# A change to a kernel

A Trainium2 kernel in raw Bass. Each change is traced through the code before it is run; then its result is given, and at the end why.

## The inputs

The reference program's inputs, by name, type and shape:

~~~text
x: float32 [16, 128, 256]
fside_S2_0: float32 [128]
ctx_2048: float32 [16, 128, 256]
L0_attn_W_Q: float32 [16, 256, 128]
L0_attn_b_Q: float32 [16, 128]
L0_attn_W_K: float32 [16, 256, 128]
L0_attn_b_K: float32 [16, 128]
L0_attn_W_V: float32 [16, 256, 128]
L0_attn_b_V: float32 [16, 128]
L0_attn_W_O: float32 [16, 128, 256]
L0_attn_b_O: float32 [256]
L0_xattn_k: float32 [16, 256]
L0_ffn_gate_w: float32 [16, 256]
L0_ffn_expert_gate_up: float32 [16, 352, 256]
L0_ffn_expert_down: float32 [16, 256, 176]
L0_ffn_shared_gate_up: float32 [1408, 256]
L0_ffn_shared_down: float32 [256, 704]
L0_ffn_shared_gate_vec: float32 [1, 256]
~~~

## The kernel

This version passes the check below. Parts that the changes do not touch are left out, as marked.

~~~python
import numpy as np
import concourse.bass as bass
from concourse import mybir
from contextlib import ExitStack
F32 = mybir.dt.float32
F32R = mybir.dt.float32r
ALU = mybir.AluOpType
ACT = mybir.ActivationFunctionType
AX = mybir.AxisListType
BATCH, SEQ, D = 16, 128, 256
HEADS, DH = 16, 128
PAIRS = HEADS // 2
GB = 4
GROUPS = BATCH // GB
GT = GB * SEQ
CH = D // 128
# ... lines 17 to 22 left out
W_AT = [p % WRING for p in range(PAIRS)]
# ... lines 24 to 28 left out
EXPERTS, TOPK, INTER, SHARED = 16, 4, 176, 704
# ... lines 30 to 32 left out
SLAST = SHARED - 128 * (SCH - 1)
LG = EXPERTS + 2
TOKENS = BATCH * SEQ
# ... lines 36 to 43 stand in the diff
LAST_SUMS = [(SLOTS + i) % SUMS for i in range(SUMS)]
CROSS_AT = 130724
POOL_KV = 12
SUM_ORDER = (3, 0, 1, 2)
TURNS = ((0, True), (1, True), (0, False), (2, True), (3, True), (1, False))
TURN_AT = (2, 2, 0, 1, 0, 1)
# ... lines 50 to 52 left out
def gus_part(q):
    return slice(q * SBLK * 128 // PARTS, (q + 1) * SBLK * 128 // PARTS)
def gus_parts(i):
    return -(-min(2 * i + 2, SBLK) * PARTS // SBLK)
# ... lines 57 to 62 left out
def shared_bank(k, i):
    return (i + (SLOTS if k == GROUPS - 1 else 0)) % 2
def comb_at(nth, j):
# ... lines 66 to 76 stand in the diff
    with ExitStack() as ctx:
        def sb(name, shape, dt=F32, c=ctx):
            return c.enter_context(nc.sbuf_tensor(name, shape, dt))
        def bank(name):
            return ctx.enter_context(nc.psum_tensor(name, [128, 512], F32))
        def sem(name):
            return ctx.enter_context(nc.semaphore(name))
        banks = [bank(f"bank{i}") for i in range(8)]
        x = sb("x", [128, BATCH, D])
        ident = sb("ident", [128, 128])
# ... lines 87 to 102 left out
        at = 3 * EXPERTS + 2
        token_id = route[:, at:at + BATCH]
        spare_id = route[:, at + BATCH:at + BATCH + 1]
        diag = sb("diag", [128, 128], BF16)
        slot_e = sb("slot_e", [128, 128])
        match = sb("match", [128, 2, TOPK])
        found = sb("found", [128, SLOTS])
        token_at = sb("token_at", [128, SLOTS], U32)
# ... lines 111 to 113 left out
        topf = sb("topf", [128, GB, 8])
# ... lines 115 to 120 left out
        dest = sb("dest", [128, BATCH * TOPK], U32)
        expw = sb("expw", [128, BATCH, TOPK + 1])
        wsum = sb("wsum", [128, BATCH])
        weight = sb("weight", [128, BATCH, TOPK])
# ... lines 125 to 128 left out
        before = sb("before", [128, EXPERTS])
        skipped = sb("skipped", [128, EXPERTS])
        slot = sb("slot", [128, 2])
        table = sb("table", [2, 128], I32)
# ... lines 133 to 157 left out
        zeros = sb("zeros", [128, 4, XW], c=tctx)
# ... lines 159 to 172 left out
        xn = sb("xn", [128, GB, D], c=xctx)
# ... lines 174 to 188 left out
        gctx = ExitStack()
# ... lines 190 to 198 left out
        gctx = ExitStack()
        ysb = [sb(f"ysb{i}", [128, D], c=gctx) for i in range(YBUFS)]
        eh = [sb(f"eh{i}", [128, 256], c=gctx) for i in range(2)]
        eht = [sb(f"eht{i}", [128, 128], c=gctx) for i in range(2)]
        rest_hi = [sb(f"rest_hi{i}", [128, 128], F32R, gctx) for i in range(2)]
        rest_lo = [sb(f"rest_lo{i}", [128, 128], F32R, gctx) for i in range(2)]
        gctx.close()
# ... lines 206 to 213 stand in the diff
        xe_hi = [sb(f"xe_hi{i}", [128, CH, 128], F32R, gctx) for i in range(2)]
        xe_lo = [sb(f"xe_lo{i}", [128, CH, 128], F32R, gctx) for i in range(2)]
        gctx.close()
        again = sb("again", [128, GB, D], c=ectx)
        gctx = ExitStack()
        gue_raw = sb("gue_raw", [128, EXPERTS, CH, 2 * INTER], c=gctx)
        gctx.close()
        gctx = ExitStack()
        ys = [sb(f"ys{j}", [128, SUMS, GB, D], c=gctx) for j in range(GROUPS)]
        gctx.close()
# ... lines 224 to 273 left out
        vt_ready = sem("vt_ready")
# ... lines 275 to 287 left out
        gus_loaded = [sem(f"gus_loaded{q}") for q in range(PARTS)]
# ... lines 289 to 296 left out
        zero_ready = sem("zero_ready")
# ... lines 298 to 303 stand in the diff
        logit_ready = sem("logit_ready")
        logit_taken = sem("logit_taken")
        top_done = sem("top_done")
        run_zero = sem("run_zero")
# ... lines 308 to 319 left out
        sg_done = sem("sg_done")
# ... lines 321 to 327 stand in the diff
        es_done = sem("es_done")
# ... lines 329 to 335 left out
        ey_ready = sem("ey_ready")
        ey_taken = sem("ey_taken")
        comb_done = sem("comb_done")
        stored = sem("stored")
        scattered = [sem(f"scattered{g}") for g in range(GROUPS)]
        xe_loaded = [sem(f"xe_loaded{i}") for i in range(4)]
        y_stored = [sem(f"y_stored{i}") for i in range(SUMS)]
        diag_ready, spread, spread_taken, matched, id_ready = [sem(n) for n in ("diag_ready", "spread", "spread_taken", "matched", "id_ready")]
        ys_loaded = [[sem(f"ys_loaded{i}_{j}") for j in range(GROUPS)] for i in range(SUMS)]
# ... lines 345 to 356 left out
        def _(sp):
            sp.dma_start(x[:, 0:GB, :], x_in[:, 0:GB, :]).then_inc(x_in_sem[0], 16)
            sp.dma_start(ident[:], ident_in).then_inc(ident_loaded, 16)
            def keep_wo(q):
                at = W_AT[q]
                sp.wait_ge(wo_hi_done, q + 1)
                sp.wait_ge(wo_lo_done, q + 1)
                sp.dma_start(wo_dram[q, 0], wo_hi[:, at].bitcast(F32)).then_inc(w_stored[at], 16)
                sp.dma_start(wo_dram[q, 1], wo_lo[:, at].bitcast(F32)).then_inc(w_stored[at], 16)
            def load_wo(q):
                at = W_AT[q]
                sp.dma_start(wo_hi[:, at].bitcast(F32), wo_dram[q, 0]).then_inc(w_loaded[at], 16)
                sp.dma_start(wo_lo[:, at].bitcast(F32), wo_dram[q, 1]).then_inc(w_loaded[at], 16)
# ... lines 370 to 373 left out
                sp.dma_start(w_dram[p, 1], w_lo[:, W_AT[p]].bitcast(F32)).then_inc(w_stored[W_AT[p]], 16)
# ... lines 375 to 381 stand in the diff
                    if n >= 2:
# ... lines 383 to 411 left out
                if p > 1:
# ... lines 413 to 419 stand in the diff
                for p in range(PAIRS):
                    at = W_AT[p]
                    if g == 1 and W_NTH[p] == 0:
                        sp.wait_ge(w_stored[at], 64 * W_USES[at])
# ... lines 424 to 428 left out
                    sp.dma_start(w_hi[:, at].bitcast(F32), w_dram[p, 0]).then_inc(w_loaded[at], 16)
                    sp.dma_start(w_lo[:, at].bitcast(F32), w_dram[p, 1]).then_inc(w_loaded[at], 16)
# ... lines 431 to 434 left out
                    if g == 2 and p < SUMS:
                        rows = sums_dram[p].rearrange("(n p) d -> p n d", p=128)
                        sp.dma_start(rows, zeros[:, 0, 0:D].unsqueeze(1).to_broadcast([128, TOKENS // 128 + 1, D])).then_inc(sums_zero, 16)
# ... lines 438 to 447 left out
            sp.wait_ge(scattered[GROUPS - 3], 16 * GB * TOPK)
# ... lines 449 to 452 left out
            for g in range(2, GROUPS):
                sp.wait_ge(zero_filled[g], 16 * PARTS)
# ... lines 455 to 459 left out
            sp.dma_start(dne[:], down_in).then_inc(down_loaded, 16)
# ... lines 461 to 474 stand in the diff
                sp.wait_ge(y_stored[i], 16 * len(range(i, SLOTS, SUMS)))
                for j in SUM_ORDER:
                    rows = sums_dram[i][j * GT:(j + 1) * GT, :]
                    sp.dma_start(ys[j][:, i], rows.rearrange("(b p) d -> p b d", b=GB)).then_inc(ys_loaded[i][j], 16)
            for j in (0, 3, 1, 2):
                if j < GROUPS - 1:
                    sp.wait_ge(comb_done, comb_at(SUMS - 1, j))
# ... lines 482 to 488 left out
        def _(pe):
            pe.wait_ge(ident_loaded, 16)
            for _ in range(14):
                nc.tensor.matmul(banks[7][:, 0:128], ident[:], ident[:], start=True, stop=True)
# ... lines 493 to 499 left out
            def token_turn(n):
                g, routed = TURNS[n]
                if routed:
                    pe.wait_ge(xh_ready, GB * (g + 1))
                else:
# ... lines 505 to 512 stand in the diff
                hi, lo = th[TURN_AT[n]], tl[TURN_AT[n]]
                pe.wait_ge(tl_done, CH * (n + 1))
# ... lines 515 to 698 left out
            def step(g, p, live, first):
# ... lines 700 to 731 left out
                if live(3):
                    r = (p - 3) % PAIRS
                    at = W_AT[(p - 1) % PAIRS]
# ... lines 735 to 758 left out
                if live(1):
# ... lines 760 to 763 left out
                    for b in range(GB):
                        t = slice(b * SEQ, (b + 1) * SEQ)
                        for i in range(2):
                            for h in range(2):
                                rows = slice(64 * h, 64 * h + 64)
# ... lines 769 to 782 left out
                for i, col in enumerate((QE, QO, KE, KO)):
                    if live(0):
# ... lines 785 to 788 left out
                        if not first and i == 0:
                            at = W_AT[p]
# ... lines 791 to 813 left out
            def shared_down(k, i):
# ... lines 815 to 821 left out
                if i == 0 and k == GROUPS - 1:
                    pe.wait_ge(ey_taken, SLOTS)
                for b in (0, 2, 1, 3):
                    rows = slice(0, 128)
                    if i == SCH - 1:
                        rows = slice(128 - SLAST, 128) if b < 2 else slice(0, SLAST)
                    last = nc.tensor.matmul(banks[6 + b // 2][:, (b % 2) * D:(b % 2 + 1) * D],
# ... lines 829 to 842 stand in the diff
                    pe.wait_ge(eh_done, s - 1)
                product3(banks[2 + s % 2][:, 0:2 * INTER],
                         [(xe_hi[s % 2][:, c, :], xe_lo[s % 2][:, c, :],
# ... lines 846 to 848 left out
            def slot_turn(s):
# ... lines 850 to 853 left out
                nc.tensor.transpose(banks[4 + s % 2][:, 0:128], eh[s % 2][:, 0:128], ident[:])
                nc.tensor.transpose(banks[4 + s % 2][:, 128:256], eh[s % 2][:, 128:256],
                                    ident[:]).then_inc(eht_ready, 1)
            def slot_down(s, e):
                pe.wait_ge(eht_taken, s + 1)
                if s >= 2:
                    pe.wait_ge(ey_taken, s - 1)
# ... lines 861 to 929 left out
            nc.tensor.transpose(banks[1][0:2, 256:384], slot[:], ident[:]).then_inc(slot_turned, 1)
            pe.wait_ge(diag_ready, 1)
            nc.tensor.matmul(banks[1][:, 384:512], count[:, 1, :], diag[:], start=True, stop=True,
                             skip_group_check=True).then_inc(spread, 1)
# ... lines 934 to 942 stand in the diff
            pe.wait_ge(down_loaded, 3 * 16)
# ... lines 944 to 946 left out
            for s in range(SLOTS + 2):
                if s < SLOTS:
# ... lines 949 to 956 stand in the diff
                    shared_gate(GROUPS - 1, 0)
                if 1 <= s <= SLOTS:
                    slot_turn(s - 1)
                if s == SLOTS:
# ... lines 961 to 965 left out
        def _(act):
            def split_hi(n):
# ... lines 968 to 972 left out
                nc.scalar.copy(w_hi[:, W_AT[p], n % CH, :], raw[n % 2][:]).then_inc(w_hi_done, 1)
            def out_hi(q):
# ... lines 975 to 981 left out
                nc.scalar.copy(wo_hi[:, W_AT[q]], wo_raw[:, 2 * r:2 * r + 2, :]).then_inc(wo_hi_done, 1)
            def route_exp(g):
                bs = slice(g * GB, (g + 1) * GB)
# ... lines 985 to 992 left out
            def gus_high(q):
                act.wait_ge(gus_loaded[q], 16)
                nc.scalar.copy(gus_hi[:, :, gus_part(q)], gus_raw[:, :, gus_part(q)]).then_inc(gus_hi_done, 1)
# ... lines 996 to 1005 left out
            def take_turned(dst, h, ready, taken):
                for c in range(CH):
                    act.wait_ge(ready, 2 * h + c + 1)
                    nc.scalar.copy(dst[:, c * GB:(c + 1) * GB, :],
                                   banks[c][:].rearrange("p (b t) -> p b t", b=GB)).then_inc(taken, 1)
            def tokens_high(n):
                for c in range(CH):
                    act.wait_ge(tt_ready, CH * n + c + 1)
# ... lines 1014 to 1017 left out
                        act.wait_ge(logit_ready, 3)
# ... lines 1019 to 1024 stand in the diff
                    nc.scalar.copy(gate_hi[:], gate[:]).then_inc(gate_hi_done, 1)
# ... lines 1026 to 1030 left out
            def step(g, p, live, first):
# ... lines 1032 to 1057 left out
                if live(2):
                    for i in range(4):
# ... lines 1060 to 1069 left out
                        if i < 2:
# ... lines 1071 to 1073 left out
                            nc.scalar.copy(prob_t[h][:], pt_bank[:].rearrange("p (b n) -> p b n", b=GB)).then_inc(pt_taken, 1)
# ... lines 1075 to 1081 left out
                        if i == 2 and p == 3 and g > 0 and live(0):
                            take_turned(v_t, g - 1, vt_ready, vt_taken)
                        if i >= 2:
# ... lines 1085 to 1087 left out
                            nc.scalar.copy(z_hi[h][:], prob_t[h][:]).then_inc(z_hi_done, 1)
                        if i == 2 and live(1) and order == (1, 0):
                            take_values(0)
                if g == GROUPS and p == 0:
                    tokens_high(2)
# ... lines 1093 to 1098 stand in the diff
                    exps(0)
                    exps(1)
                if first and p < PAIRS - 1:
                    split_hi(2 * p + 2)
                    split_hi(2 * p + 3)
# ... lines 1104 to 1109 stand in the diff
                    root((g - 1) * GB, g * GB)
            attention(step)
            def expert_high(lo, hi):
                for e in range(lo, hi):
# ... lines 1114 to 1116 left out
                    nc.scalar.copy(gue_hi[:, e], gue_raw[:, e]).then_inc(gue_hi_done, 1)
            root(BATCH - GB, BATCH)
            shared_silu(0, 2)
            take_turned(v_t, GROUPS - 1, vt_ready, vt_taken)
# ... lines 1121 to 1127 left out
            expert_high(4, EARLY)
            root(BATCH - GB, BATCH)
# ... lines 1130 to 1135 stand in the diff
            expert_high(EARLY + 2, EARLY + 4)
            shared_silu(1, 5)
            tokens_high(5)
            expert_high(EARLY + 4, EXPERTS)
            def rest_high(part):
                e = slice(part * GB, (part + 1) * GB)
                if part == 0:
                    act.wait_ge(down_loaded, 3 * 16)
                    act.wait_ge(tt_ready, CH * len(TURNS))
                act.wait_ge(dnp_lo_done, part)
                nc.scalar.copy(again[0:64].bitcast(F32R), dnp[0:64, e].bitcast(F32))
                nc.scalar.copy(dnp[64:128, e], dnp[64:128, e].bitcast(F32)).then_inc(dnp_hi_done, 1)
            for i in range(SCH):
                shared_silu(2, i)
                if i < PARTS_DOWN:
# ... lines 1151 to 1160 stand in the diff
                    act.wait_ge(hm_done, 3 * SCH)
                else:
                    act.wait_ge(eh_done, s - 1)
                nc.scalar.activation(sg[(s + 1) % 2][:, 0:INTER], banks[2 + s % 2][:, 0:INTER], ACT.Silu).then_inc(es_done, 1)
            def slot_turned_take(s):
                act.wait_ge(eht_ready, s + 1)
                if s >= 2:
# ... lines 1168 to 1182 stand in the diff
        def _(pool):
            nc.gpsimd.memset(zeros[:], 0.0).then_inc(zero_ready, 1)
            def z_low(g, p, live):
                s = g * PAIRS + p
                for h in range(2):
                    pool.wait_ge(z_hi_done, s * 2 - 4 + h + 1)
                    nc.gpsimd.tensor_tensor(z_lo[h][:], prob_t[h][:], z_hi[h][:].bitcast(F32),
                                            ALU.subtract).then_inc(z_lo_done, 1)
            def core_step(g, p, live, first):
# ... lines 1192 to 1194 left out
                for m in range(2):
# ... lines 1196 to 1200 left out
                    if m == 0 and live(1):
                        pool.wait_ge(rtotal_ready, s * 2 - 1)
                        nc.gpsimd.tensor_tensor(prob[0][:], prob[0][:],
                                                rtotal[:, 0, :].unsqueeze(2).to_broadcast([128, GB, SEQ]),
                                                ALU.mult).then_inc(prob_ready[0], 1)
                        pool.wait_ge(prob_ready[0], s)
                if p == 1 and live(0):
# ... lines 1208 to 1210 left out
                    nc.gpsimd.tensor_tensor(xg, xg, bo[:].unsqueeze(1).to_broadcast([128, GB, D]),
                                            ALU.add).then_inc(bo_added, 1)
                    pool.wait_ge(bo_added, g + 1)
            def pool_rot(m, s):
                nc.gpsimd.tensor_tensor(rot[m][1][:], turn[m][1], turn[m][2], ALU.add).then_inc(rot_pool, 1)
# ... lines 1216 to 1226 stand in the diff
                for j in range(2):
                    pool.wait_ge(skip_taken, 2 * h + j + 1)
                    xs = x[:, h * GB + 2 * j:h * GB + 2 * j + 2, :]
                    nc.gpsimd.tensor_tensor(xs, xs, vcs[:, 2 * j:2 * j + 2, :], ALU.add).then_inc(skip_added, 1)
            def cross_kv(h, f):
# ... lines 1232 to 1241 left out
                nc.gpsimd.tensor_tensor(kv[f % 4][:], c_t[:, :, ch].unsqueeze(3).to_broadcast(wide),
                                        v_t[:, :, ch].unsqueeze(2).to_broadcast(wide), ALU.mult).then_inc(kv_ready, 1)
# ... lines 1244 to 1273 left out
        def _(dve):
# ... lines 1275 to 1309 left out
            def normalise(dst, b, done):
                nc.vector.tensor_scalar(dst, x[:, b, :], mv[:, b, 0:1], rstd[:, b:b + 1],
                                        ALU.subtract, ALU.mult).then_inc(done, 1)
            token_stats(0, GB)
            def split_lo(n):
                dve.wait_ge(w_hi_done, n + 1)
                at = W_AT[n // CH]
# ... lines 1317 to 1323 left out
            def step(g, p, live, first):
# ... lines 1325 to 1371 left out
                for m in range(2):
                    t = turn[m]
                    if live(0):
# ... lines 1375 to 1377 left out
                        nc.vector.tensor_tensor(rot[m][0][:], t[0], t[3], ALU.subtract).then_inc(rot_dve, 1)
                if live(1):
                    dve.wait_ge(rtotal_ready, s * 2)
                    nc.vector.tensor_tensor(prob[1][:], prob[1][:],
                                            rtotal[:, 1, :].unsqueeze(2).to_broadcast([128, GB, SEQ]),
                                            ALU.mult).then_inc(prob_ready[1], 1)
# ... lines 1384 to 1396 left out
            def cross_head(h):
# ... lines 1398 to 1403 stand in the diff
                dve.wait_ge(skip_loaded, 2 * 16)
# ... lines 1405 to 1408 left out
                nc.vector.scalar_tensor_tensor(vcs[:], xn[:], skip[:], ctxg[:], ALU.mult, ALU.mult).then_inc(vcs_ready, 1)
            def cross_skip(h, j, o):
                dve.wait_ge(skip_summed, 2 * h + j + 1)
                b = slice(2 * j, 2 * j + 2)
                nc.vector.tensor_tensor(vcs[:, b, :], o[:].rearrange("p (b n) -> p b n", b=2),
                                        ctxg[:, b, :], ALU.mult).then_inc(skip_taken, 1)
            def cross_mult(h, f, o):
# ... lines 1416 to 1421 left out
                nc.vector.tensor_tensor(zc[f % 2][:], o[:].rearrange("p (n j i) -> p n j i", j=RANKS, i=RANKS),
                                        c_t[:, :, ch].unsqueeze(2).to_broadcast(wide), ALU.mult).then_inc(y_taken, 1)
            def late_kv(f):
# ... lines 1425 to 1427 left out
                nc.vector.tensor_tensor(kv[f % 4][:], c_t[:, :, ch].unsqueeze(3).to_broadcast(wide),
                                        v_t[:, :, ch].unsqueeze(2).to_broadcast(wide), ALU.mult).then_inc(kv_late, 1)
# ... lines 1430 to 1435 left out
            def cross_add(h):
                dve.wait_ge(skip_added, 2 * (h + 1))
                for j in range(2):
                    dve.wait_ge(back_ready, 2 * h + j + 1)
                    xs = x[:, h * GB + 2 * j:h * GB + 2 * j + 2, :]
                    nc.vector.tensor_tensor(xs, banks[j][:].rearrange("p (b n) -> p b n", b=2), xs,
                                            ALU.add).then_inc(back_added, 1)
            def tokens_low(n):
                at = TURN_AT[n]
                for c in range(CH):
                    dve.wait_ge(th_done, CH * n + c + 1)
                    nc.vector.tensor_tensor(tl[at][:, c, :], banks[c][:], th[at][:, c, :].bitcast(F32),
                                            ALU.subtract).then_inc(tl_done, 1)
# ... lines 1449 to 1453 left out
            def logits_take(g, bank):
                bs = slice(g * GB, (g + 1) * GB)
                dve.wait_ge(logit_ready, g + 1)
                nc.vector.tensor_copy(logit[:, bs, :], bank[:, 0:GB * LG].rearrange("p (b e) -> p b e", b=GB)).then_inc(logit_taken, 1)
            def route_choose(g):
                bs = slice(g * GB, (g + 1) * GB)
# ... lines 1460 to 1463 left out
                for b in range(GB):
# ... lines 1465 to 1471 stand in the diff
                    h[:], iota.unsqueeze(1).unsqueeze(1).to_broadcast([128, GB, TOPK, EXPERTS]),
                    topf[:, :, 0:TOPK].unsqueeze(3).to_broadcast([128, GB, TOPK, EXPERTS]), ALU.is_equal))
                if g:
                    dve.wait_ge(rank_ready, g)
                with nc.allow_low_precision(reason="sums of four flags, of which one at most is set"):
                    stepped(nc.vector.tensor_reduce(chosen[:], h[:].rearrange("p b k e -> p b e k"), AX.X, ALU.add))
                for b in range(GB):
                    at = g * GB + b
                    last = nc.vector.tensor_tensor(run[:, at + 1, :], run[:, at, :], chosen[:, b, :], ALU.add)
# ... lines 1481 to 1484 left out
            def route_shift(g):
                bs = slice(g * GB, (g + 1) * GB)
                nc.vector.tensor_tensor(expw[:, bs, 0:TOPK], top[:, bs, 0:TOPK],
                                        top[:, bs, 0:1].to_broadcast([128, GB, TOPK]), ALU.subtract)
                nc.vector.tensor_scalar(expw[:, bs, TOPK], logit[:, bs, EXPERTS], -1.0, None, ALU.mult).then_inc(shifted, 1)
            def route_weights(g):
                bs = slice(g * GB, (g + 1) * GB)
                dve.wait_ge(exp_ready, g + 1)
                nc.vector.tensor_reduce(wsum[:, bs], expw[:, bs, 0:TOPK], AX.X, ALU.add)
                nc.vector.tensor_scalar(share[:, bs], expw[:, bs, TOPK], 1.0, None, ALU.add).then_inc(weight_step, 1)
                dve.wait_ge(weight_step, 3 * g + 1)
                nc.vector.reciprocal(wsum[:, bs], wsum[:, bs])
                nc.vector.reciprocal(share[:, bs], share[:, bs]).then_inc(weight_step, 1)
                dve.wait_ge(weight_step, 3 * g + 2)
# ... lines 1499 to 1505 stand in the diff
                                        ebase.unsqueeze(1).to_broadcast([128, GB, EXPERTS]), ALU.add).then_inc(rank_taken, 1)
                dve.wait_ge(rank_taken, g + 1)
            def route_dest(g):
                stepped(nc.vector.tensor_tensor(place[:], hit[g % 2][:], pos[:].unsqueeze(2).to_broadcast([128, GB, TOPK, EXPERTS]),
                                                ALU.mult))
                stepped(nc.vector.tensor_reduce(destf[:], place[:], AX.X, ALU.add))
                nc.vector.tensor_copy(dest[:, g * GB * TOPK:(g + 1) * GB * TOPK],
# ... lines 1513 to 1516 left out
            def slot_table():
# ... lines 1518 to 1532 left out
                nc.vector.tensor_scalar(slot[:, 1:2], slot[:, 1:2], slot_row, float(EXPERTS * TOKENS), ALU.add, ALU.min).then_inc(slot_ready, 1)
                dve.wait_ge(slot_ready, 1)
                nc.vector.tensor_scalar(diag[:], ident[:], slot[:, 0:1], None, ALU.mult).then_inc(diag_ready, 1)
            def slot_table_take():
                dve.wait_ge(slot_turned, 1)
                dve.wait_ge(spread, 1)
                nc.vector.tensor_copy(table[:], banks[1][0:2, 256:384]).then_inc(table_ready, 1)
                nc.vector.tensor_copy(slot_e[:], banks[1][:, 384:512]).then_inc(spread_taken, 1)
            def shared_mult(k, i):
# ... lines 1542 to 1545 left out
                if i < SCH - 1:
                    dve.wait_ge(upb_ready, k * (SCH - 1) + i + 1)
                    nc.vector.tensor_tensor(hs[n % 2][:], banks[4 + shared_bank(k, i)][:], sg[n % 2][:], ALU.mult).then_inc(hm_done, 1)
                else:
                    h = slice(128 - SLAST, 128)
                    for own, to in ((slice(0, GT // 2), h), (slice(GT // 2, GT), slice(0, SLAST))):
                        last = nc.vector.tensor_tensor(hs[n % 2][to, own], banks[2 + shared_bank(k, i)][h, own], sg[n % 2][h, own], ALU.mult)
                    last.then_inc(hm_done, 1)
            def shared_add(k):
                dve.wait_ge(hm_used, SCH * (k + 1))
                for b in range(GB):
                    t = SHARED_OF[k] * GB + b
                    nc.vector.scalar_tensor_tensor(x[:, t, :], banks[6 + b // 2][:, (b % 2) * D:(b % 2 + 1) * D],
# ... lines 1559 to 1571 stand in the diff
                for b in range(GB):
                    normalise(again[:, b, :], g * GB + b, xs_ready)
            def expert_low(e):
                dve.wait_ge(gue_hi_done, e + 1)
                nc.vector.tensor_tensor(gue_lo[:, e], gue_raw[:, e], gue_hi[:, e].bitcast(F32), ALU.subtract).then_inc(gue_lo_done, 1)
            def gus_low(q):
                f = gus_part(q)
                dve.wait_ge(gus_hi_done, q + 1)
                nc.vector.tensor_tensor(gus_lo[:, :, f], gus_raw[:, :, f], gus_hi[:, :, f].bitcast(F32),
                                        ALU.subtract).then_inc(gus_lo_done, 1)
# ... lines 1582 to 1587 stand in the diff
                    dve.wait_ge(run_zero, 1)
                    dve.wait_ge(consts_loaded, 3 * 16)
# ... lines 1590 to 1610 left out
                if p == 2 and h >= 0:
                    for i in range(2):
                        dve.wait_ge(wo_done, g * PAIRS)
                        dve.wait_ge(bo_added, g)
                        xs = x[:, h * GB + 2 * i:h * GB + 2 * i + 2, :]
# ... lines 1616 to 1686 left out
            cross_add(last)
            dve.wait_ge(back_added, 2 * GROUPS)
# ... lines 1689 to 1695 stand in the diff
            route_choose(last)
            route_shift(last)
            shared_mult(1, 4)
            route_weights(last)
# ... lines 1700 to 1705 stand in the diff
            tokens_low(5)
# ... lines 1707 to 1709 left out
            def rest_low(part):
                e = slice(part * GB, (part + 1) * GB)
                dve.wait_ge(dnp_hi_done, part + 1)
                nc.vector.tensor_tensor(dnp[0:64, e], dnp[0:64, e].bitcast(F32), again[0:64], ALU.subtract).then_inc(dnp_lo_done, 1)
# ... lines 1714 to 1726 left out
            def slot_low(s):
# ... lines 1728 to 1735 stand in the diff
                    dve.wait_ge(eht_ready, s - 1)
# ... lines 1737 to 1749 stand in the diff
                    dve.wait_ge(ey_ready, s - 1)
# ... lines 1751 to 1760 stand in the diff
            dve.wait_ge(spread_taken, 1)
# ... lines 1762 to 1765 left out
            for i in range(2):
                nc.vector.memset(eh[i][:, INTER:192], 0.0)
# ... lines 1768 to 1782 stand in the diff
                dve.wait_ge(ys_loaded[LAST_SUMS[nth]][j], 16)
# ... lines 1784 to 1792 left out
            dve.wait_ge(comb_done, comb_at(SUMS - 1, GROUPS - 1))
# ... lines 1794 to 1866 left out
~~~

## The check

Each version is built for the chip and then run in the instruction-level simulator with its race detector on. The run must end, and the outputs must be finite and agree with the reference within bounds. A version can fail by a data race, a semaphore race, a deadlock, NaN or inf, wrong values, a read of memory that it has not written, or a refusal by the build. The simulator fills memory that was never written with NaN and refuses most reads of bytes that still belong to an earlier tile.

## Change 1, to the kernel above

~~~diff
--- before.py
+++ after.py
@@ -36,8 +36,11 @@
 SLOTS = (TOKENS * TOPK + EXPERTS * 127) // 128
 ROWS = EXPERTS * TOKENS + 128
 PARTS = 4
-XW = D + 2 * TOPK + 1
-TOKEN_AT = D + 2 * TOPK
+META = D // 2
+METAS = 2 * TOPK + 1
+PLANE = META + 16
+XW = 2 * PLANE
+TOKEN_AT = META + 2 * TOPK
 FAR = 100000.0
 YBUFS = 3
 SUMS = 3
@@ -66,11 +69,12 @@
     return GROUPS * nth + SUM_ORDER.index(j) + 1
 U32 = mybir.dt.uint32
 I32 = mybir.dt.int32
+U16 = mybir.dt.uint16
 BF16 = mybir.dt.bfloat16
 def decoder(nc, x_in, wqkv_in, bqk_in, bv_in, wo_in, bo_in, trig_in, mask_in, ident_in,
             ctx_in, ctxt_in, skip_in, toep_in, same_in, gate_in, gue_in, gus_in, down_in, down2_in, downs_in,
             count_in, route_in, out):
-    rows_dram = nc.dram_tensor("xs", (ROWS, XW), F32, kind="Internal").ap()
+    rows_dram = nc.dram_tensor("xs", (ROWS, XW), U32, kind="Internal").ap()
     sums_dram = [nc.dram_tensor(f"sums{i}", (TOKENS + 128, D), F32, kind="Internal").ap() for i in range(SUMS)]
     w_dram = nc.dram_tensor("w_dram", (PAIRS, 2, 128, CH, PW), F32, kind="Internal").ap()
     wo_dram = nc.dram_tensor("wo_dram", (PAIRS, 2, 128, 2, D), F32, kind="Internal").ap()
@@ -206,8 +210,8 @@
         th += [sb("th1", [128, CH, GT], F32R, ectx), th_early]
         tl += [sb("tl1", [128, CH, GT], F32R, ectx), tl_early]
         gctx = ExitStack()
-        xe_all = sb("xe_all", [128, 4, XW], c=gctx)
-        xe = [xe_all[:, i, :] for i in range(4)]
+        xe = [sb(f"xe{i}", [128, CH, 128], c=gctx) for i in range(4)]
+        xe_meta = [sb(f"xe_meta{i}", [128, METAS], c=gctx) for i in range(4)]
         gctx.close()
         xh = sb("xh", [128, GB, XW], c=ectx)
         gctx = ExitStack()
@@ -298,6 +302,7 @@
         zero_filled = [sem(f"zero_filled{g}") for g in range(GROUPS)]
         xs_ready, cnt_taken = [sem(n) for n in ("xs_ready", "cnt_taken")]
         xh_ready = sem("xh_ready")
+        xh_split = sem("xh_split")
         tt_ready = sem("tt_ready")
         th_done = sem("th_done")
         tl_done = sem("tl_done")
@@ -321,7 +326,6 @@
         hm_done = sem("hm_done")
         hm_used = sem("hm_used")
         acc_added = sem("acc_added")
-        et_ready = sem("et_ready")
         eh_hi_done = sem("eh_hi_done")
         eh_lo_done = sem("eh_lo_done")
         eup_ready = sem("eup_ready")
@@ -375,7 +379,7 @@
             def fill(q, part):
                 es = slice(part * EXPERTS // PARTS, (part + 1) * EXPERTS // PARTS)
                 rows = rows_dram[0:EXPERTS * TOKENS, :].rearrange("(e q p r) d -> q p e r d", q=GROUPS, p=128, r=4)[q]
-                sp.dma_start(rows[:, es], zeros[:].unsqueeze(1).to_broadcast([128, EXPERTS // PARTS, 4, XW])).then_inc(zero_filled[q], 16)
+                sp.dma_start(rows[:, es], zeros[:].bitcast(U32).unsqueeze(1).to_broadcast([128, EXPERTS // PARTS, 4, XW])).then_inc(zero_filled[q], 16)
             n = 0
             for p in range(PAIRS):
                 for c in range(CH):
@@ -413,7 +417,7 @@
                     keep_wo(p - 1)
                 if p == PAIRS - 1:
                     sp.wait_ge(zero_ready, 1)
-                    sp.dma_start(rows_dram[EXPERTS * TOKENS:ROWS, :], zeros[:, 0, :]).then_inc(zero_filled[0], 16)
+                    sp.dma_start(rows_dram[EXPERTS * TOKENS:ROWS, :], zeros[:, 0, :].bitcast(U32)).then_inc(zero_filled[0], 16)
             keep(PAIRS - 1)
             keep_wo(PAIRS - 1)
             for g in range(1, GROUPS):
@@ -461,14 +465,16 @@
             for g in range(GROUPS):
                 sp.wait_ge(scattered[g], 16 * GB * TOPK)
             sp.wait_ge(table_ready, 1)
-            def slot_rows(s):
-                return bass.ds(sp.value_load(table[1:2, s:s + 1], min_val=0, max_val=ROWS - 128), 128)
+            planes = rows_dram.bitcast(U16).rearrange("r (h c) -> (r h) c", h=2)
             def slot_load(s):
-                sp.dma_start(xe[s % 4][:], rows_dram[slot_rows(s), :]).then_inc(xe_loaded[s % 4], 16)
+                at = sp.value_load(table[1:2, s:s + 1], min_val=0, max_val=ROWS - 128)
+                sp.dma_start_transpose(xe[s % 4][:].bitcast(U16),
+                                       planes[bass.ds(at * 2, 2 * 128), 0:D]).then_inc(xe_loaded[s % 4], 16)
+                sp.dma_start(xe_meta[s % 4][:].bitcast(U32), rows_dram[bass.ds(at, 128), META:META + METAS]).then_inc(xe_loaded[s % 4], 16)
             for s in range(4):
                 slot_load(s)
             for s in range(SLOTS - 4):
-                sp.wait_ge(et_ready, s + 1)
+                sp.wait_ge(eh_lo_done, s + 1)
                 sp.wait_ge(id_ready, s + 1)
                 slot_load(s + 4)
             for i in LAST_SUMS:
@@ -505,8 +511,9 @@
                     pe.wait_ge(xs_ready, GB * (g + 1))
                 for c in range(CH):
                     for b in range(GB):
-                        src = xh[:, b, c * 128:(c + 1) * 128] if routed else again[:, b, c * 128:(c + 1) * 128]
-                        last = nc.tensor.transpose(banks[c][:, b * 128:(b + 1) * 128], src, ident[:])
+                        src = xn if routed and g < GROUPS - 1 else again
+                        last = nc.tensor.transpose(banks[c][:, b * 128:(b + 1) * 128],
+                                                   src[:, b, c * 128:(c + 1) * 128], ident[:])
                     last.then_inc(tt_ready, 1)
             def token_logits(g, o):
                 n = TURN_OF[True][g]
@@ -829,14 +836,6 @@
                                             hs[n % 2][rows, b * 128:(b + 1) * 128], dns[rows, i, :],
                                             start=(i == 0 and b % 2 == 0), stop=(i == SCH - 1), skip_group_check=True)
                 last.then_inc(hm_used, 1)
-            def slot_transpose(s):
-                pe.wait_ge(xe_loaded[s % 4], 16 * (s // 4 + 1))
-                if s >= 2:
-                    pe.wait_ge(eh_lo_done, s - 1)
-                for c in range(CH):
-                    last = nc.tensor.transpose(banks[s % 2][:, c * 128:(c + 1) * 128],
-                                               xe[s % 4][:, c * 128:(c + 1) * 128], ident[:])
-                last.then_inc(et_ready, 1)
             def slot_up(s, e):
                 pe.wait_ge(eh_lo_done, s + 1)
                 if s >= 2:
@@ -934,9 +933,6 @@
             for i in range(3, SCH):
                 unit(2, i)
             pe.wait_ge(table_ready, 1)
-            pe.wait_ge(spread_taken, 1)
-            slot_transpose(0)
-            slot_transpose(1)
             shared_down(2, SCH - 1)
             pe.wait_ge(gue_hi_done, EXPERTS)
             pe.wait_ge(gue_lo_done, EXPERTS)
@@ -949,8 +945,6 @@
                     slot_up(s, experts[s % 4])
                 if s + 1 < SLOTS:
                     experts[(s + 1) % 4] = slot_expert(s + 1)
-                if s + 2 < SLOTS:
-                    slot_transpose(s + 2)
                 if s >= 2:
                     slot_down(s - 2, experts[(s - 2) % 4])
                 if s == SLOTS:
@@ -1019,6 +1013,15 @@
                     if n == 5 and c == 0:
                         act.wait_ge(gate_ready, 2 * SCH)
                     nc.scalar.copy(th[TURN_AT[n]][:, c, :], banks[c][:]).then_inc(th_done, 1)
+            def split_rows(g):
+                act.wait_ge(xh_ready, GB * (g + 1))
+                if g:
+                    act.wait_ge(scattered[g - 1], 16 * GB * TOPK)
+                else:
+                    act.wait_ge(run_zero, 1)
+                src = xn if g < GROUPS - 1 else again
+                nc.scalar.copy(xh[:].bitcast(U16).rearrange("p b (h c) -> p b h c", h=2)[:, :, :, 0:D],
+                               src[:].bitcast(U16).rearrange("p b (c h) -> p b h c", h=2)).then_inc(xh_split, 1)
             def beside_first(g, p, live):
                 if g == 1 and p == 1:
                     act.wait_ge(consts_loaded, 3 * 16)
@@ -1093,6 +1096,7 @@
                 if g == GROUPS and p == 1:
                     tokens_high(3)
                     shared_silu(0, 1)
+                    split_rows(2)
                 if first and p == 5:
                     root(GB, BATCH)
                 if live(1):
@@ -1104,6 +1108,8 @@
                     for q in range(0 if p == 1 else p + 1, p + 2):
                         if p:
                             out_hi(q)
+                if p == 1 and 1 < g < GROUPS:
+                    split_rows(g - 2)
                 if p == 3 and g > 1 and live(0):
                     route_exp(g - 2)
                 if p == 2 and 0 < g < GROUPS:
@@ -1130,6 +1136,7 @@
             shared_silu(1, 2)
             shared_silu(1, 3)
             tokens_high(4)
+            split_rows(GROUPS - 1)
             expert_high(EARLY, EARLY + 2)
             shared_silu(1, 4)
             route_exp(GROUPS - 1)
@@ -1151,10 +1158,10 @@
                     rest_high(i)
             act.wait_ge(dnp_lo_done, PARTS_DOWN)
             def slot_high(s):
-                act.wait_ge(et_ready, s + 1)
+                act.wait_ge(xe_loaded[s % 4], 2 * 16 * (s // 4 + 1))
                 if s >= 2:
                     act.wait_ge(eup_ready, s - 1)
-                nc.scalar.copy(xe_hi[s % 2][:], banks[s % 2][:, 0:D].rearrange("p (c t) -> p c t", c=CH)).then_inc(eh_hi_done, 1)
+                nc.scalar.copy(xe_hi[s % 2][:], xe[s % 4][:]).then_inc(eh_hi_done, 1)
             def slot_silu(s):
                 act.wait_ge(eup_ready, s + 1)
                 if s < 2:
@@ -1168,15 +1175,24 @@
                     act.wait_ge(ey_ready, s - 1)
                 nc.scalar.copy(rest_hi[s % 2][:], banks[4 + s % 2][:, 128:256]).then_inc(rest_hi_done, 1)
                 nc.scalar.copy(eht[s % 2][:], banks[4 + s % 2][:, 0:128]).then_inc(eht_taken, 1)
+            def slot_out(s):
+                act.wait_ge(ey_ready, s + 1)
+                act.wait_ge(id_ready, s + 1)
+                if s >= YBUFS:
+                    act.wait_ge(y_stored[(s - YBUFS) % SUMS], 16 * ((s - YBUFS) // SUMS + 1))
+                nc.scalar.activation(ysb[s % YBUFS][:], banks[6 + s % 2][:, 0:D], ACT.Copy,
+                                     scale=found[:, s:s + 1]).then_inc(ey_taken, 1)
             slot_high(0)
             slot_high(1)
-            for s in range(SLOTS + 1):
+            for s in range(SLOTS + 2):
                 if s < SLOTS:
                     slot_silu(s)
                 if s + 2 < SLOTS:
                     slot_high(s + 2)
-                if s >= 1:
+                if 1 <= s <= SLOTS:
                     slot_turned_take(s - 1)
+                if s >= 2:
+                    slot_out(s - 2)
             for i in range(SCH):
                 shared_silu(GROUPS - 1, i)
         @block.gpsimd
@@ -1216,11 +1232,13 @@
                 pool.wait_ge(rot_pool, s * 2 + m + 1)
             def scatter(g, lo, hi):
                 pool.wait_ge(dest_ready, g + 1)
+                pool.wait_ge(xh_split, g + 1)
                 pool.wait_ge(zero_filled[g], 16 * (PARTS + (g == 0)))
                 for n in range(lo, hi):
                     at = g * GB * TOPK + n
                     nc.gpsimd.indirect_dma_start(
-                        rows_dram, bass.IndirectOffsetOnAxis(ap=dest[:, at:at + 1], axis=0), xh[:, n // TOPK, :], None
+                        rows_dram, bass.IndirectOffsetOnAxis(ap=dest[:, at:at + 1], axis=0),
+                        xh[:, n // TOPK, :].bitcast(U32), None
                     ).then_inc(scattered[g], 16)
                 pool.wait_ge(scattered[g], 16 * hi)
             def cross_skip(h):
@@ -1398,6 +1416,7 @@
                 token_roots(h * GB, (h + 1) * GB)
                 if h:
                     dve.wait_ge(vt_ready, 2 * h)
+                    dve.wait_ge(xh_split, h)
                 for b in range(GB):
                     normalise(xn[:, b, :], h * GB + b, xn_ready)
                 dve.wait_ge(xn_ready, GB * (h + 1))
@@ -1465,7 +1484,9 @@
                     last = nc.vector.max_index(topi[:, b, :], top[:, g * GB + b, :], logit[:, g * GB + b, 0:EXPERTS])
                 stepped(last)
                 stepped(nc.vector.tensor_copy(topf[:], topi[:]))
-                nc.vector.tensor_copy(xh[:, :, D:D + TOPK], topf[:, :, 0:TOPK])
+                if g:
+                    dve.wait_ge(scattered[g - 1], 16 * GB * TOPK)
+                nc.vector.tensor_copy(xh[:, :, META:META + TOPK], topf[:, :, 0:TOPK])
                 nc.vector.tensor_copy(xh[:, :, TOKEN_AT], token_id[:, bs])
                 h = hit[g % 2]
                 stepped(nc.vector.tensor_tensor(
@@ -1499,7 +1520,7 @@
                 nc.vector.tensor_tensor(weight[:, bs], expw[:, bs, 0:TOPK],
                                         wsum[:, bs].unsqueeze(2).to_broadcast([128, GB, TOPK]), ALU.mult).then_inc(weight_step, 1)
                 dve.wait_ge(weight_step, 3 * g + 3)
-                nc.vector.tensor_copy(xh[:, :, D + TOPK:TOKEN_AT], weight[:, bs, :])
+                nc.vector.tensor_copy(xh[:, :, META + TOPK:TOKEN_AT], weight[:, bs, :])
             def route_place(g, bank):
                 dve.wait_ge(rank_ready, g + 1)
                 nc.vector.tensor_tensor(pos[:], bank[:, 0:GB * EXPERTS].rearrange("p (b e) -> p b e", b=GB),
@@ -1559,13 +1580,17 @@
                                                    share[:, t:t + 1], x[:, t, :], ALU.mult, ALU.add).then_inc(acc_added, 1)
             def tokens_normal(g):
                 token_roots(g * GB, (g + 1) * GB)
-                if g:
-                    dve.wait_ge(scattered[g - 1], 16 * GB * TOPK)
+                if g < GROUPS - 1:
+                    dve.wait_ge(vt_ready, 2 * (g + 1))
+                else:
+                    dve.wait_ge(tt_ready, CH * 3)
+                dst = xn if g < GROUPS - 1 else again
                 for b in range(GB):
-                    normalise(xh[:, b, 0:D], g * GB + b, xh_ready)
+                    normalise(dst[:, b, :], g * GB + b, xh_ready)
             def tokens_again(g):
                 if g:
-                    dve.wait_ge(tt_ready, CH * 3)
+                    dve.wait_ge(tt_ready, CH * 5)
+                    dve.wait_ge(xh_split, GROUPS)
                 else:
                     dve.wait_ge(rot_dve, 2 * PAIRS * GROUPS)
                     dve.wait_ge(rot_pool, 2 * PAIRS * GROUPS)
@@ -1582,6 +1607,8 @@
             def beside(g, p, live):
                 h = g - 1
                 if g == 1 and p == 1:
+                    nc.vector.memset(xh[:, :, META + METAS:PLANE], 0.0)
+                    nc.vector.memset(xh[:, :, PLANE + META:XW], 0.0)
                     dve.wait_ge(gate_hi_done, 1)
                     nc.vector.tensor_tensor(gate_lo[:], gate[:], gate_hi[:].bitcast(F32), ALU.subtract).then_inc(gate_lo_done, 1)
                     nc.vector.memset(run[:, 0, :], 0.0).then_inc(run_zero, 1)
@@ -1689,7 +1716,6 @@
             token_moments(last * GB, BATCH)
             tokens_normal(last)
             shared_mult(1, 2)
-            tokens_again(1)
             shared_mult(1, 3)
             tokens_low(4)
             logits_take(last, banks[0])
@@ -1700,6 +1726,7 @@
             route_place(last, banks[1])
             route_dest(last)
             counts_take()
+            tokens_again(1)
             shared_mult(1, 5)
             for e in range(2):
                 expert_low(e)
@@ -1728,8 +1755,8 @@
                 dve.wait_ge(eh_hi_done, s + 1)
                 if s >= 2:
                     dve.wait_ge(eup_ready, s - 1)
-                nc.vector.tensor_tensor(xe_lo[s % 2][:], banks[s % 2][:, 0:D].rearrange("p (c t) -> p c t", c=CH),
-                                        xe_hi[s % 2][:].bitcast(F32), ALU.subtract).then_inc(eh_lo_done, 1)
+                nc.vector.tensor_tensor(xe_lo[s % 2][:], xe[s % 4][:], xe_hi[s % 2][:].bitcast(F32),
+                                        ALU.subtract).then_inc(eh_lo_done, 1)
             def slot_mult(s):
                 dve.wait_ge(es_done, s + 1)
                 if s >= 2:
@@ -1737,13 +1764,6 @@
                 h, up = sg[(s + 1) % 2][:, 0:INTER], banks[2 + s % 2][:, INTER:2 * INTER]
                 nc.vector.tensor_tensor(eh[s % 2][:, 0:INTER], up, h, ALU.mult)
                 nc.vector.tensor_tensor(eh[s % 2][:, 192:192 + IREST], up[:, 128:INTER], h[:, 128:INTER], ALU.mult).then_inc(eh_done, 1)
-            def slot_out(s):
-                dve.wait_ge(ey_ready, s + 1)
-                if s >= YBUFS:
-                    dve.wait_ge(y_stored[(s - YBUFS) % SUMS], 16 * ((s - YBUFS) // SUMS + 1))
-                dve.wait_ge(id_ready, s + 1)
-                nc.vector.tensor_scalar(ysb[s % YBUFS][:], banks[6 + s % 2][:, 0:D], found[:, s:s + 1], None,
-                                        ALU.mult).then_inc(ey_taken, 1)
             def slot_rest(s):
                 dve.wait_ge(eht_taken, s + 1)
                 if s >= 2:
@@ -1751,10 +1771,11 @@
                 nc.vector.tensor_tensor(rest_lo[s % 2][64:128, :], banks[4 + s % 2][64:128, 128:256],
                                         rest_hi[s % 2][64:128, :].bitcast(F32), ALU.subtract).then_inc(rest_lo_done, 1)
             def slot_ids(s):
-                dve.wait_ge(xe_loaded[s % 4], 16 * (s // 4 + 1))
-                nc.vector.scalar_tensor_tensor(match[:, s % 2], xe[s % 4][:, D:D + TOPK], slot_e[:, s:s + 1],
-                                               xe[s % 4][:, D + TOPK:TOKEN_AT], ALU.is_equal, ALU.mult).then_inc(matched, 1)
-                nc.vector.tensor_scalar(token_at[:, s:s + 1], xe[s % 4][:, TOKEN_AT:TOKEN_AT + 1], FAR, spare_id,
+                dve.wait_ge(xe_loaded[s % 4], 2 * 16 * (s // 4 + 1))
+                m = xe_meta[s % 4]
+                nc.vector.scalar_tensor_tensor(match[:, s % 2], m[:, 0:TOPK], slot_e[:, s:s + 1],
+                                               m[:, TOPK:2 * TOPK], ALU.is_equal, ALU.mult).then_inc(matched, 1)
+                nc.vector.tensor_scalar(token_at[:, s:s + 1], m[:, 2 * TOPK:METAS], FAR, spare_id,
                                         ALU.add, ALU.min)
                 dve.wait_ge(matched, s + 1)
                 nc.vector.tensor_reduce(found[:, s:s + 1], match[:, s % 2], AX.X, ALU.add).then_inc(id_ready, 1)
@@ -1768,15 +1789,13 @@
                 nc.vector.memset(eh[i][:, 192 + IREST:256], 0.0)
                 nc.vector.memset(rest_lo[i][0:64, :].bitcast(F32), 0.0)
             shared_add(2)
-            for s in range(SLOTS + 2):
+            for s in range(SLOTS + 1):
                 if s < SLOTS:
                     slot_mult(s)
                 if s + 2 < SLOTS:
                     slot_low(s + 2)
                     slot_ids(s + 2)
-                if s >= 2:
-                    slot_out(s - 2)
-                if 1 <= s <= SLOTS:
+                if s >= 1:
                     slot_rest(s - 1)
             def combine(nth, j):
                 xj = x[:, GB * j:GB * (j + 1), :]
~~~

### Trace

1. Hunks in order.
- Constants: META=128, METAS=9, PLANE=144, XW=288 (was 265), TOKEN_AT=136.
- `U16` is added and `rows_dram` becomes U32.
- `xe` becomes four [128,2,128] tiles plus four `xe_meta` [128,9]. `xh` and `zeros` grow with XW.
- Semaphore `xh_split` is added and `et_ready` removed.
- Both zero fills are bitcast.
- `slot_load` issues a DMA transpose plus a metadata DMA, both on `xe_loaded`, and SP waits on `eh_lo_done`.
- `token_turn` reads `xn` or `again`.
- `slot_transpose` and its calls go, along with PE's `spread_taken` wait.
- ACT gains `split_rows` and `slot_out`. `slot_high` reads `xe`.
- `scatter` waits on `xh_split`.
- `cross_head`, `route_choose`, `route_weights`, `tokens_normal` and `tokens_again` get new waits and columns.
- Two memsets of `xh` padding are added, and `tokens_again(1)` moves.
- `slot_low` and `slot_ids` read the new tiles, and the DVE loop loses `slot_out`.

2. Row layout. One row is 288 words, or 576 uint16. `(h c)` with h=2 gives c=288. Plane 0 fills uint16 0..255, words 0..127; plane 1 fills uint16 288..543, words 144..271. Metadata takes words 128..136. The memsets `META + METAS:PLANE` and `PLANE + META:XW` cover 137..143 and 272..287. The union is 0..287, so a scatter of all of `xh[:, b, :]` reads no unwritten word.

3. Are the halves rebuilt in the right order? The source view `(c h)` sends the low half of channel c to plane 0 and the high half to plane 1. `planes` has rows 2r+h of 288 uint16, and rows 2·at to 2·at+255 cover 128 tokens. Transposing [256,256] puts channel 128c+p on partition p, chunk c, at free position 2r+h. Read as float32, that is token r, channel 128c+p. It matches what the PE transpose gave.

4. Does ACT change the halves? Its compute is FP32, and integers up to 65535 are exact in it, so a uint16 to uint16 copy keeps the bits. Both sides hold 4·2·256 elements in three free dims. The operands are in SBUF, where the PSUM narrow-write rule does not apply.

5. DMA transpose rules: issued from SP, destination SBUF, 2-byte elements, 256 rows (a multiple of 16). The Trainium skill's DMA page warns that two transposing streams in flight corrupt each other; the printed lines have only SP transposing. It also asks for 32-byte alignment in SBUF. Each `xe` tile is 1024 bytes, so all four share the alignment of the first, whose base depends on left-out allocations. The three-dim output and register offset are the builder's matter; the bounds hold: at ≤ ROWS-128 gives a top row of 2·ROWS-1. The alignment stays open.

6. `xe_loaded[i]` gets 16 from each of two DMAs. The waits are 32 at s=0, 64 at s=4 and 32·(s//4+1) in general, always the full sum of everything issued. The next pair goes out after `eh_lo_done` ≥ s+1 and `id_ready` ≥ s+1. Both follow complete loads, and `eh_lo_done` follows `eh_hi_done`. Every reader of `xe[s%4]` and `xe_meta[s%4]` has finished, so no partial count can meet a wait.

7. `xe` is opened and closed just before `xh`, so the two share bytes. `slot_load` follows waits on every `scattered[g]` at 256. Those scatters wait for `xh_split` g+1 and `dest_ready` g+1, so the writes and reads of `xh` are over. `xe` plus metadata is 4096+144 bytes against 4608 for `xh`.

8. Who orders `xh` between groups? ACT `split_rows(g)` waits for `scattered[g-1]` ≥ 256 and DVE `route_choose(g)` does too, before its metadata. The weights come later on DVE. ACT and DVE write disjoint words. `scatter` waits for both producers.

9. `xn` reuse. `tokens_normal(g)` waits for `vt_ready` 2(g+1), when PE has read the cross input. `cross_head(h)` then waits for `xh_split` h, but PE `token_turn` also reads `xn`, and `split_rows` itself waits only for `xh_ready`. Is PE's read ordered? At the tail ACT runs `tokens_high(3)`, which waits for `tt_ready` 8, and then `split_rows(2)`. That covers `cross_head(3)`. For groups 0 and 1, the ACT `tokens_high` and DVE `tokens_low` calls are left out. `route_exp(g-2)` at p==3 needs the logits, which need that turn, so it falls near p 1 to 3. The printed text does not contradict the order.

10. `again`. Turn 2 reads it first, and `tokens_normal(3)` waits for `tt_ready` 6, after three turns. Turn 3 is group 2 and reads `xn`. Turn 4 reads `again`, and `tokens_again(1)` waits for `tt_ready` 10 and `xh_split` 4. Turn 5 then waits for `xs_ready` 8. Does moving `tokens_again(1)` after `counts_take` block anything? Turn 5 overwrites banks 0 and 1, which hold the logits and ranks taken before that point, so PE has to come after them anyway. `shared_mult(1, 5)` follows on DVE. No cycle shows.

11. Could `split_rows` deadlock? Group 0 at step (2,1) needs `xh_ready` 4 and `run_zero` 1 from step (1,1). Group 1 at (3,1) needs `scattered[0]`, which the old `tokens_normal(1)` also needed. Group 3 needs `scattered[2]`, whose `xh_split` 3 comes from ACT at (4,1), earlier on the same queue.

12. Expert loop on ACT. At s=0 it runs silu(0) and high(2). At s=2 `slot_out(0)` waits for `ey_ready` 1 from PE's `slot_down(0)` in trip 2, whose `eht_taken` 1 came from ACT trip 1. In a middle trip s=20, take(19) needs PE turn(19), behind down(18), which needs `ey_taken` 17; ACT's out(16) in trip 18 supplied it. At the last trip, SLOTS+1, out(SLOTS-1) needs down(SLOTS-1). The left-out PE lines at s==SLOTS could matter if they waited on a shared silu of the last group. `slot_high(s+2)` needs `eup_ready` s+1 from PE trip s, and DVE `slot_rest(s-1)` needs `eht_taken` s from ACT trip s. It closes.

13. `slot_out` operands: PSUM input, SBUF output, and a [128,1] float32 scale written by DVE before `id_ready` s+1, which ACT waits for. `ysb` reuse keeps its `y_stored` wait. Banks 6 and 7 alternate, and PE waits for `ey_taken` s-1 before reusing one. The last group's first `shared_down` waits for `ey_taken` SLOTS.

14. Removed `spread_taken` on PE: it guarded bank 1 before `slot_transpose`. The printed later PE work uses banks 2 to 7. DVE keeps its own `spread_taken` wait before reading `slot_e`.

15. Space: `zeros` and `xh` each gain 368 bytes. `tokens_again(0)` waits for the rotations, which suggests `again` lies over attention buffers, so a larger `xh` shifts that overlay. The `xh` padding is now written at step (1,1). The allocations are left out and the total cannot be formed; this is residual risk, as is the use of `CROSS_AT`.

16. Weighing. No printed line yields a certain fault. The riskiest new access is SP's transpose into `xe[s % 4]`; the `scattered` waits, `eh_lo_done`, `id_ready` and the 32-per-turn wait close its ordering. What remains is a build refusal over alignment or space, then a race over the unseen overlay or the early reads of `xn`. The forecast is a pass.

Verdict before the run: it passes the check (chance of passing: 70 in 100).

### Result

The version passed the check. It also gave the right result on a Trainium2 chip.

## Why change 1 passed

A near version produced NaN or inf:

~~~text
NonfiniteError: xh has 64 nan elements, 0.1736111111111111%
~~~

From that version to this one:

~~~diff
--- before.py
+++ after.py
@@ -75,5 +75,5 @@
             ctx_in, ctxt_in, skip_in, toep_in, same_in, gate_in, gue_in, gus_in, down_in, down2_in, downs_in,
             count_in, route_in, out):
-    rows_dram = nc.dram_tensor("xs", (ROWS, XW), F32, kind="Internal").ap()
+    rows_dram = nc.dram_tensor("xs", (ROWS, XW), U32, kind="Internal").ap()
     sums_dram = [nc.dram_tensor(f"sums{i}", (TOKENS + 128, D), F32, kind="Internal").ap() for i in range(SUMS)]
     w_dram = nc.dram_tensor("w_dram", (PAIRS, 2, 128, CH, PW), F32, kind="Internal").ap()
@@ -380,5 +380,5 @@
                 es = slice(part * EXPERTS // PARTS, (part + 1) * EXPERTS // PARTS)
                 rows = rows_dram[0:EXPERTS * TOKENS, :].rearrange("(e q p r) d -> q p e r d", q=GROUPS, p=128, r=4)[q]
-                sp.dma_start(rows[:, es], zeros[:].unsqueeze(1).to_broadcast([128, EXPERTS // PARTS, 4, XW])).then_inc(zero_filled[q], 16)
+                sp.dma_start(rows[:, es], zeros[:].bitcast(U32).unsqueeze(1).to_broadcast([128, EXPERTS // PARTS, 4, XW])).then_inc(zero_filled[q], 16)
             n = 0
             for p in range(PAIRS):
@@ -418,5 +418,5 @@
                 if p == PAIRS - 1:
                     sp.wait_ge(zero_ready, 1)
-                    sp.dma_start(rows_dram[EXPERTS * TOKENS:ROWS, :], zeros[:, 0, :]).then_inc(zero_filled[0], 16)
+                    sp.dma_start(rows_dram[EXPERTS * TOKENS:ROWS, :], zeros[:, 0, :].bitcast(U32)).then_inc(zero_filled[0], 16)
             keep(PAIRS - 1)
             keep_wo(PAIRS - 1)
@@ -471,5 +471,5 @@
                 sp.dma_start_transpose(xe[s % 4][:].bitcast(U16),
                                        planes[bass.ds(at * 2, 2 * 128), 0:D]).then_inc(xe_loaded[s % 4], 16)
-                sp.dma_start(xe_meta[s % 4][:], rows_dram[bass.ds(at, 128), META:META + METAS]).then_inc(xe_loaded[s % 4], 16)
+                sp.dma_start(xe_meta[s % 4][:].bitcast(U32), rows_dram[bass.ds(at, 128), META:META + METAS]).then_inc(xe_loaded[s % 4], 16)
             for s in range(4):
                 slot_load(s)
@@ -1238,5 +1238,6 @@
                     at = g * GB * TOPK + n
                     nc.gpsimd.indirect_dma_start(
-                        rows_dram, bass.IndirectOffsetOnAxis(ap=dest[:, at:at + 1], axis=0), xh[:, n // TOPK, :], None
+                        rows_dram, bass.IndirectOffsetOnAxis(ap=dest[:, at:at + 1], axis=0),
+                        xh[:, n // TOPK, :].bitcast(U32), None
                     ).then_inc(scattered[g], 16)
                 pool.wait_ge(scattered[g], 16 * hi)
~~~

The split makes words that are no longer floats. `split_rows` gathers the low 16 bits of each channel of `xn` or `again` into one plane of `xh`, so each 32-bit word there joins the low mantissa bits of two neighbouring channels. Read as float32, such a word is NaN or inf when eight of those mantissa bits, now the exponent field, are all ones.

The near version scattered `xh[:, n // TOPK, :]` as F32, and the run reported `xh has 64 nan elements, 0.1736111111111111%`. One such source has 128 · 288 = 36,864 words, and 64 of them is exactly that share. The low plane has 128 · 128 = 16,384 words, and one in 256 of random bits gives 64; the words are likely those, as the message names no column. It is not a gap in the padding, which the two memsets fill.

This version moves the same bytes with `xh[:, n // TOPK, :].bitcast(U32)` into a U32 `rows_dram`. No float check applies, and since both sides have one dtype no cast arises. The halves become floats again only after `sp.dma_start_transpose` rejoins them in `xe`. The rule that float DMA operands are tested for NaN comes from the message. That the F32 form would copy the bits intact on a chip is not run.

The trace in hindsight. The forecast was right. One clause is false as written: step 9 says that `split_rows` waits only for `xh_ready`, while it also waits for `run_zero` or `scattered[g - 1]`, as steps 8 and 11 say; neither wait orders PE's read of that group's `xn`, so the question of step 9 stands. Step 3 decided most of it: the halves return to channel 128c+p in token order. Step 4 kept the bits through ACT, and steps 6 to 8 closed the ordering. No step, however, asked what the scrambled words look like as float32; step 1 mentions only that `rows_dram` becomes U32 and that the fills are bitcast, and passes over the bitcast in `scatter`. That was the riskiest point. Step 9 for groups 0 and 1 and step 15 on the overlay rested on left-out lines. The pass, together with the right result on the chip, settles for this build the alignment doubt of step 5 and the space doubt of step 15.

To carry over. When a change repacks float bits into halves, check under which dtype every later DMA or instruction reads the packed words, and that both sides of each DMA share an integer dtype until the halves are rejoined.
